# A change to a kernel

A Trainium2 kernel in Tile. Each change is traced through the code before it is run; then its result is given, and at the end why.

## The inputs

The reference program's inputs, by name, type and shape:

~~~text
x: float32 [6250, 256]
src: int32 [200000]
dst: int32 [200000]
L0_gnn_W: float32 [256, 256]
L0_gnn_b: float32 [256]
L0_mix_Wqkv: float32 [768, 256]
L0_mix_ln1_g: float32 [256]
L0_mix_ln1_b: float32 [256]
L0_mix_W1: float32 [256, 256]
L0_mix_b1: float32 [256]
L0_mix_W2: float32 [256, 256]
L0_mix_b2: float32 [256]
L0_mix_ln2_g: float32 [256]
L0_mix_ln2_b: float32 [256]
L0_ffn_gate_w: float32 [256, 8]
L0_ffn_gate_b: float32 [8]
L0_ffn_w1: float32 [8, 256, 1024]
L0_ffn_b1: float32 [8, 1024]
L0_ffn_w2: float32 [8, 1024, 256]
L0_ffn_b2: float32 [8, 256]
~~~

## The kernel

This version passes the check below. Parts that the changes do not touch are left out, as marked.

~~~python
from contextlib import ExitStack
import concourse.bass as bass
import concourse.tile as tile
from concourse import mybir
from concourse._compat import with_exitstack
F32 = mybir.dt.float32
BF16 = mybir.dt.bfloat16
I32 = mybir.dt.int32
U16 = mybir.dt.uint16
AF = mybir.ActivationFunctionType
OP = mybir.AluOpType
AX = mybir.AxisListType
PSUM = bass.MemoryType.PSUM
DRAM = bass.MemoryType.DRAM
P = 128
N_NODES = 6250
N_EDGES = 200000
D = 256
NB = 49
TAIL = N_NODES - (NB - 1) * P
NT = (N_EDGES + P - 1) // P
LAST = N_EDGES - (NT - 1) * P
NC = (NT + P - 1) // P
SE = 64
LP, LR = 125, 25
LN = 8
SN, ST = 112, 7
SW = 384
TRASH = 6400
AGR = TRASH + P
ND = (NB + 1) // 2
NDC = ND // 5
GN = 6
NG = 22
HID = NB * GN // 2
NGB = NB // 2
EB = 34
NGT = NGB * EB
NGC = (NGT + P - 1) // P
# ... lines 40 to 45 stand in the diff
CAP = 977
SLOTS = N_EXP * CAP
NCT = (CAP + P - 1) // P
EPS = 1e-5
FAR = 1.0e6
@with_exitstack
def graph_block_kernel(
    ctx: ExitStack,
    tc: tile.TileContext,
    x, src, dst, gnn_w, gnn_b, wqkv_t, ln1_g, ln1_b, w1_t, b1_c, w2_t, b2, ln2_g, ln2_b,
    gate_w, gate_b, fw1, fb1_c, fw2, fb2, out,
):
    nc = tc.nc
    V = nc.vector
    def rows(t):
        return P if t < NB - 1 else TAIL
    def node_rows(ap, t0, n):
        r = rows(t0)
        return ap[t0 * P:t0 * P + n * r, :].rearrange("(t p) d -> p t d", p=r)
    fours = [(t, 4) for t in range(0, NB - 1, 4)] + [(NB - 1, 1)]
    twos = [(t, 2) for t in range(0, NB - 1, 2)] + [(NB - 1, 1)]
    const = ctx.enter_context(tc.tile_pool(name="const", bufs=1))
    keep = ctx.enter_context(tc.tile_pool(name="keep", bufs=1))
    dram = ctx.enter_context(tc.tile_pool(name="dram", bufs=1, space=DRAM))
    def iota(pool, shape, name, pattern, base=0, mult=0, dtype=F32):
        o = pool.tile(shape, dtype, name=name)
        nc.gpsimd.iota(o, pattern=pattern, base=base, channel_multiplier=mult,
                       allow_small_or_imprecise_dtypes=True)
        return o
    g_dram = dram.tile([N_NODES, 3 * D], BF16, name="g_dram")
    agg = dram.tile([AGR, D], F32, name="agg")
    deg_dram = dram.tile([AGR, 1], F32, name="deg_dram")
    q_dram = dram.tile([len(twos), P, 2, 2 * P], F32, name="q_dram")
    xbuf = dram.tile([SLOTS, ROW], F32, name="xbuf")
    main = ExitStack()
    lists = main.enter_context(tc.tile_pool(name="lists", bufs=1))
    idx = lists.tile([P, NGC * P], I32, name="idx")
    rel = lists.tile([P, NGC * P], F32, name="rel")
    hiT = lists.tile([P, NDC, 2, 5 * NG], F32, name="hiT")
    loT = lists.tile([P, NDC, 2, 5 * NG], F32, name="loT")
    big = main.enter_context(tc.tile_pool(name="big", bufs=1))
    xs3 = big.tile([P, NB, 3 * D], BF16, name="xs3")
    xv = xs3.bitcast(F32)
    wpool = main.enter_context(tc.tile_pool(name="wts", bufs=1))
    mx = main.enter_context(tc.tile_pool(name="mx", bufs=1))
    mps = main.enter_context(tc.tile_pool(name="mmps", bufs=3, space=PSUM))
    early = ExitStack()
    raw = early.enter_context(tc.tile_pool(name="raw", bufs=1, side="right"))
    rwx = ExitStack()
    rw = rwx.enter_context(tc.tile_pool(name="raww", bufs=2, side="right"))
    rps = early.enter_context(tc.tile_pool(name="rawps", bufs=1, space=PSUM))
    kps = early.enter_context(tc.tile_pool(name="kvps", bufs=1, space=PSUM))
    LE = LR * SE
# ... lines 99 to 111 stand in the diff
    V.tensor_scalar(ident, jp, 0.0, None, op0=OP.is_equal)
    identb = const.tile([P, P], BF16, name="identb")
    V.tensor_copy(identb, ident)
    upto = const.tile([P, P], F32, name="upto")
    V.tensor_scalar(upto, jp, 0.0, None, op0=OP.is_ge)
    ones = const.tile([P, P], F32, name="ones")
    V.memset(ones, 1.0)
    pid = iota(const, [P, NB], "pid", [[P, NB]], mult=1)
    valid = const.tile([P, NB], F32, name="valid")
    V.tensor_scalar(valid, pid, float(N_NODES) - 0.5, None, op0=OP.is_lt)
    iota8 = iota(const, [P, N_EXP], "iota8", [[1, N_EXP]])
    iota8p = const.tile([P, N_EXP], F32, name="iota8p")
    V.tensor_scalar(iota8p, iota8, float(N_EXP), None, op0=OP.add)
    rowb = iota(const, [P, P], "rowb", [[1, P]], dtype=BF16)
    hib = iota(const, [P, NB * GN], "hib", [[1, NB * GN]], base=-HID, dtype=BF16)
    nz = SLOTS // P
    blank = raw.tile([P, nz, 2], F32, name="blank")
    V.memset(blank[:, :, 0:1], 0.0)
    V.memset(blank[:, :, 1:2].bitcast(I32), int(FAR))
    zeros = raw.tile([P, D], F32, name="zeros")
    V.memset(zeros, 0.0)
    mv = keep.tile([P, NB, 2], F32, name="mv")
    rstd = keep.tile([P, NB], F32, name="rstd")
    nmr = keep.tile([P, NB], F32, name="nmr")
    dinv = keep.tile([P, NB], F32, name="dinv")
    kvb = keep.tile([P, 2, 132], F32, name="kvb")
    base = keep.tile([P, N_EXP], F32, name="base")
    V.memset(base, 0.0)
    mstat = keep.tile([P, 6, 2], F32, name="mstat")
    V.memset(mstat, 1.0)
    def rsqrt(pool, o, v, add, name, bufs=1):
        r, w = v.shape
        def t(k):
            return pool.tile([P, w], F32, name=f"rs_{k}{name}", tag=f"rs_{k}{name}", bufs=bufs)[:r]
        h, s, y = t("h"), t("s"), t("y")
        V.tensor_scalar(h, v, add, -0.5, op0=OP.add, op1=OP.mult)
        V.tensor_scalar(y.bitcast(I32), h.bitcast(I32), -0.5, float(0x5F3759DF - 2 ** 22 - 2 ** 30),
                        op0=OP.mult, op1=OP.add)
        for k in range(3):
            V.tensor_mul(s, y, y)
            V.tensor_mul(s, s, h)
            V.scalar_tensor_tensor(o if k == 2 else y, s, 1.5, y, op0=OP.add, op1=OP.mult)
    def bank():
        return mps.tile([P, 512], F32, name="mm", tag="mm")
    def pair(tag, bufs, name):
        return mx.tile([P, 2, D], F32, name=name, tag=tag, bufs=bufs)
    def turn(s, r, n):
        tp = bank().rearrange("p (c m) -> p c m", c=2)
        for c in range(2):
# ... lines 161 to 205 stand in the diff
    V.tensor_scalar(p16, p16i, float(LN), None, op0=OP.mult)
    off16 = iota(raw, [P, P], "off16", [[1, P]])
    V.tensor_scalar(off16, off16, p16, None, op0=OP.subtract)
    grp = iota(raw, [P, ST], "grp", [[-16, ST]], mult=1)
# ... lines 210 to 326 stand in the diff
    V.tensor_scalar(selg, pg, pid[:, 0:1], None, op0=OP.is_equal)
    sel5 = raw.tile([P, 5, 5, NG], F32, name="sel5")
    V.memset(sel5, 0.0)
    for b in range(5):
        V.tensor_copy(sel5[:, b, b, :], selg)
    W = 5 * NG
# ... lines 333 to 388 stand in the diff
    gate_s = load_w(gate_w, N_EXP, "gate_s")
    b1_s = wpool.tile([P, 2], F32, name="b1_s")
    nc.sync.dma_start(b1_s, b1_c)
    g1_c = columns(ln1_g, "g1_c")
    be1_c = columns(ln1_b, "be1_c")
    gnn_b_s = spread(gnn_b, wpool, "gnn_b_s")
    ln1_g_s = spread(ln1_g, wpool, "ln1_g_s")
    lb_s = spread(ln1_b, wpool, "lb_s")
# ... lines 397 to 491 stand in the diff
        with tc.tile_pool(name="gp", bufs=1, side="right") as gp:
            def gbank(name, w=P):
                return rps.tile([P, 512], F32, name=name, tag="et_ps", bufs=2)[:, :w]
            di = gp.tile([P, NC, P], I32, name="di")
            si = gp.tile([P, NC, P], I32, name="si")
            nc.gpsimd.iota(di[:, NC - 1, :], pattern=[[1, P]], base=TRASH, channel_multiplier=0)
            V.memset(si[:, NC - 1, :], 0)
            for d, ap in ((di, dst), (si, src)):
                end = (NC - 1) * P * P
                nc.sync.dma_start(d[:, :NC - 1, :], ap[:end].rearrange("(c p e) -> p c e", p=P, e=P))
                w = (N_EDGES - end) // P
                nc.sync.dma_start(d[:w, NC - 1, :], ap[end:end + w * P].rearrange("(p e) -> p e", e=P))
                nc.sync.dma_start(d[w:w + 1, NC - 1, :LAST], ap[end + w * P:].rearrange("(p e) -> p e", p=1))
            nc.sync.dma_start(agg[N_NODES:N_NODES + 2 * P, :].rearrange("(t p) d -> p t d", p=P),
                              zeros.unsqueeze(1).to_broadcast([P, 2, D]))
            nc.sync.dma_start(agg[N_NODES + 2 * P:AGR, :], zeros[:AGR - N_NODES - 2 * P, :])
            trash = gp.tile([P, 1], F32, name="trash")
            V.tensor_scalar(trash, pid[:, 0:1], float(TRASH), None, op0=OP.add)
            dc = gp.tile([P, P], F32, name="dc")
            sc = gp.tile([P, P], I32, name="sc")
            def turned(c):
                for s, o in ((di, dc), (si, sc)):
                    cf = gp.tile([P, P], F32, name="cf", tag="dg")
                    V.tensor_copy(cf, s[:, c, :])
                    ct_ps = gbank("ct_ps")
                    nc.tensor.transpose(ct_ps, cf, ident)
                    V.tensor_copy(o, ct_ps)
            def merged(i):
# ... lines 520 to 528 left out
                V.scalar_tensor_tensor(fore, jp, 0.0, eq, op0=OP.is_lt, op1=OP.mult)
                rep = gp.tile([P, 1], F32, name="rep", tag="rep")
                V.tensor_reduce(rep, fore, AX.X, OP.add)
                V.tensor_scalar(rep, rep, 0.0, None, op0=OP.is_equal)
                to = gp.tile([P, 1], F32, name="to", tag="to")
                V.tensor_scalar(to, cur, trash, rep, op0=OP.subtract, op1=OP.mult)
                V.tensor_scalar(to, to, trash, None, op0=OP.add)
                toi = gp.tile([P, 1], I32, name="toi", tag="toi")
# ... lines 537 to 539 left out
            for c in range(NC):
                turned(c)
                with tc.For_i(0, P, 1) as i:
                    eq, toi = merged(i)
                    ct = gp.tile([P, 1], F32, name="ct", tag="ct")
                    V.tensor_reduce(ct, eq, AX.X, OP.add)
                    nc.gpsimd.indirect_dma_start(
                        out=deg_dram, out_offset=bass.IndirectOffsetOnAxis(ap=toi, axis=0),
                        in_=ct, in_offset=None, compute_op=OP.add)
# ... lines 549 to 555 stand in the diff
                    eq, toi = merged(i)
                    gi = gp.tile([P, 1], I32, name="gi", tag="gi")
                    V.tensor_copy(gi, sc[:, bass.ds(i, 1)])
                    g3 = gp.tile([P, 3 * D], BF16, name="g3", tag="g3")
                    nc.gpsimd.indirect_dma_start(
                        out=g3, out_offset=None, in_=g_dram,
                        in_offset=bass.IndirectOffsetOnAxis(ap=gi, axis=0))
# ... lines 563 to 566 left out
                        nc.tensor.matmul(sp_, eb, g3[:, h * D:(h + 1) * D], start=(h == 0), stop=(h == 2))
                    sm = gp.tile([P, D], F32, name="smg", tag="smg")
                    V.tensor_copy(sm, sp_)
                    nc.gpsimd.indirect_dma_start(
                        out=agg, out_offset=bass.IndirectOffsetOnAxis(ap=toi, axis=0),
                        in_=sm, in_offset=None, compute_op=OP.add)
            for t0, n in fours:
# ... lines 574 to 580 stand in the diff
    with tc.tile_pool(name="ga", bufs=GB, side="right") as ga, \
            tc.tile_pool(name="de", bufs=2, side="right") as de, \
            tc.tile_pool(name="gaps", bufs=2, space=PSUM) as gps, \
            tc.tile_pool(name="deps", bufs=1, space=PSUM) as dps, \
            tc.tile_pool(name="bups", bufs=2, space=PSUM) as bps, \
            tc.manual_schedule():
        sums = {}
        there = set()
        scatters = []
        def put_sum(t, ps):
            gi = t // 2
            if gi not in sums:
                sums[gi] = pair("G", 3, "ag")
            nc.scalar.copy(sums[gi][:, t % 2, :], ps)
# ... lines 595 to 607 left out
        def dense():
# ... lines 609 to 611 left out
            for u in range(ND + 1):
                for p in range(half):
# ... lines 614 to 626 left out
                    if made is not None:
                        uu, pp, oh = made
                        for i in range(2):
                            g = 2 * pp + i
                            w = GN if g < NG - 2 else 4
                            at = GN * g if g < NG - 1 else P - 4
# ... lines 633 to 671 left out
        def small(shape, name, bufs=2, dtype=F32):
# ... lines 673 to 744 left out
            def load(gi):
                if gi < NGR:
                    t0, n = twos[gi]
                    r = rows(t0)
                    xts[gi] = pair("X", 4, "xt")
                    nc.sync.dma_start(xts[gi][:r, :n, :], node_rows(x, t0, n))
                    qs[gi] = pair("Q", 2, "q")
                    nc.sync.dma_start(qs[gi][:, :, :n * r], q_dram[gi, :, :, :n * r])
# ... lines 753 to 816 left out
                    slot = slots[c] = mx.tile([P, 2, ROW], F32, name="slot", tag="slot", bufs=3)
# ... lines 818 to 912 left out
        G, Dn, S = gather(), dense(), rounds()
# ... lines 914 to 1033 left out
~~~

## The check

Each version is built for the chip and then run in the instruction-level simulator with its race detector on. The run must end, and the outputs must be finite and agree with the reference within bounds. A version can fail by a data race, a semaphore race, a deadlock, NaN or inf, wrong values, a read of memory that it has not written, or a refusal by the build. The simulator fills memory that was never written with NaN and refuses most reads of bytes that still belong to an earlier tile. Tile gives a tile its slot at its first write; tiles of one tag take their slots in the order in which the code first writes them, while other ready work may be reordered; a deadlock over slots is found when the kernel is built. The race detector takes semaphore waits and drains, with what follows from them, as order. Queue order serves between TensorE's matmuls and transposes, except in the row-tile case below; on another engine it does not order a compute instruction's write after an earlier compute instruction's read, whatever the distance. It also counts as data races, when nothing orders them, two engines on one PSUM bank and 32-partition quadrant, reads included; two matmuls from different row tiles of one tiling mode into one bank and quadrant; and two Pool instructions in which different Q7 cores both read or both write the same 16 partitions, the cores being counted from each operand's start partition. A wait on an engine's compute instruction covers its earlier compute instructions. Most reads of SBUF or PSUM bytes last written under another tensor's name are refused, padding included.

## Change 1, to the kernel above

~~~diff
--- before.py
+++ after.py
@@ -40,6 +40,8 @@
 GB = 11
 LAG = 8
 SIDE = 0.56
+NX = 6
+FIRST = 1.2
 ROW = 2 * D + 2
 N_EXP = 8
 DFF = 1024
@@ -99,13 +101,21 @@
     dl = raw.tile([LP, LE], I32, name="dl")
     for p0, p1 in ((0, 32), (32, 64), (64, 96), (96, LP)):
         nc.sync.dma_start(dl[p0:p1], dst[p0 * LE:p1 * LE].rearrange("(p e) -> p e", e=LE))
+    V.memset(xv[:, NB - 1, :], 0.0)
+    def load_w(ap, o, name, pool=wpool):
+        w = pool.tile([P, 2, o], F32, name=name)
+        nc.sync.dma_start(w, ap.rearrange("(c p) o -> p c o", p=P))
+        return w
+    def load_x(t0, n):
+        nc.sync.dma_start(xv[:rows(t0), t0:t0 + n, :D], node_rows(x, t0, n))
+    for f in fours[:2]:
+        load_x(*f)
+    wqkv_s = load_w(wqkv_t, 3 * D, "wqkv_s", raw)
+    for f in fours[2:]:
+        load_x(*f)
     nx = raw.tile([LP, 1], I32, name="nx")
     V.memset(nx, 9999)
     nc.sync.dma_start(nx[:LP - 1], dst[LE:].rearrange("(p e) -> p e", e=LE)[:, 0:1])
-    V.memset(xv[:, NB - 1, :], 0.0)
-    for t0, n in fours:
-        r = rows(t0)
-        nc.scalar.dma_start(xv[:r, t0:t0 + n, :D], node_rows(x, t0, n))
     reps = iota(raw, [P, SN * ST], "reps", [[LN, SN * ST]], dtype=mybir.dt.int16)
     jp = iota(const, [P, P], "jp", [[1, P]], mult=-1, dtype=I32)
     ident = const.tile([P, P], F32, name="ident")
@@ -161,45 +171,11 @@
             for i in range(n):
                 nc.tensor.transpose(tp[:, c, i * r:(i + 1) * r], s[:r, i, c * P:(c + 1) * P], ident[:r, :r])
         return tp
-    lastf = raw.tile([LP, LR], F32, name="lastf")
-    V.tensor_copy(lastf, dl[:, SE - 1::SE])
     oneb = raw.tile([P, 1], BF16, name="oneb")
     V.memset(oneb, 1.0)
-    cr_ps = rps.tile([P, 512], F32, name="cr_ps")
-    for g in range(LR):
-        lt = rw.tile([LP, SN * ST], BF16, name="lt", tag="lt", bufs=2)
-        V.tensor_scalar(lt, reps[:LP], lastf[:, g:g + 1], None, op0=OP.is_gt)
-        for k in range(ST):
-            nc.tensor.matmul(cr_ps[:SN, k:k + 1], lt[:, k * SN:(k + 1) * SN], oneb[:LP],
-                             start=(g == 0 and k == 0), stop=(g == LR - 1 and k == ST - 1))
-    at0 = raw.tile([SN, ST], F32, name="at0")
-    V.tensor_scalar(at0, cr_ps[:SN, :ST], float(SE), float(N_EDGES - SW), op0=OP.mult, op1=OP.min)
-    at0i = raw.tile([SN, ST], I32, name="at0i")
-    V.tensor_copy(at0i, at0)
-    one_by_one = (dst.rearrange("(n o) -> n o", o=1), src.rearrange("(n o) -> n o", o=1))
     nodef = iota(raw, [P, LN, ST], "nodef", [[1, LN], [LN * SN, ST]], mult=LN)
     negn = raw.tile([P, LN, ST], F32, name="negn")
     V.tensor_scalar(negn, nodef, -1.0, 0.5, op0=OP.mult, op1=OP.add)
-    cnt = raw.tile([SN, LN, ST], F32, name="cnt")
-    for k in range(ST):
-        er = rw.tile([SN, SW], I32, name="er", tag="er", bufs=3)
-        nc.gpsimd.indirect_dma_start(
-            out=er, out_offset=None, in_=one_by_one[0],
-            in_offset=bass.IndirectOffsetOnAxis(ap=at0i[:, k:k + 1], axis=0))
-        for i in range(LN):
-            if k % 2 == 0:
-                jr = rw.tile([SN, SW], BF16, name="jr", tag="jr", bufs=1)
-                V.tensor_scalar(jr, er, nodef[:SN, i, k:k + 1], None, op0=OP.is_lt, op1=OP.add,
-                                accum_out=cnt[:, i, k:k + 1])
-            else:
-                ja = rw.tile([SN, SW], BF16, name="ja", tag="ja", bufs=1)
-                nc.scalar.activation(ja, er, AF.Sign, bias=negn[:SN, i, k:k + 1],
-                                     accum_out=cnt[:, i, k:k + 1])
-    V.tensor_scalar(cnt[:, :, 1::2], cnt[:, :, 1::2], -0.5, float(SW // 2), op0=OP.mult, op1=OP.add)
-    full = raw.tile([SN, ST], F32, name="full")
-    V.tensor_scalar(full, at0, float(N_EDGES - SW) - 0.5, None, op0=OP.is_lt)
-    V.scalar_tensor_tensor(full, cnt[:, LN - 1, :], float(SW) - 0.5, full, op0=OP.is_ge, op1=OP.mult)
-    V.tensor_tensor(cnt, cnt, at0.unsqueeze(1).to_broadcast([SN, LN, ST]), op=OP.add)
     p16i = iota(raw, [P, 1], "p16i", [[0, 1]], mult=1, dtype=I32)
     V.tensor_scalar(p16i, p16i, 15, None, op0=OP.bitwise_and)
     p16 = raw.tile([P, 1], F32, name="p16")
@@ -210,117 +186,25 @@
     grp2 = raw.tile([P, ST], F32, name="grp2")
     V.tensor_scalar(grp2, grp, 0.0, None, op0=OP.is_ge)
     V.scalar_tensor_tensor(grp, grp, 15.5, grp2, op0=OP.is_lt, op1=OP.mult)
-    mask = raw.tile([SN, LN * ST, ST], F32, name="mask")
-    V.tensor_tensor(mask, cnt.rearrange("p i k -> p (i k)").unsqueeze(2).to_broadcast([SN, LN * ST, ST]),
-                    grp[:SN].unsqueeze(1).to_broadcast([SN, LN * ST, ST]), op=OP.mult)
-    sm_ps = rps.tile([P, 512], F32, name="sm_ps")
-    be_ps = cr_ps[:, 64:64 + NB]
-    for i in range(LN):
-        pick = rw.tile([P, P], F32, name="pick", tag="pick")
-        V.tensor_scalar(pick, off16, float(i), None, op0=OP.is_equal)
-        nc.tensor.matmul(be_ps, pick[:SN], mask[:, i * ST:(i + 1) * ST, :].rearrange("p k c -> p (k c)"),
-                         start=(i == 0), stop=(i == LN - 1))
-    begin = raw.tile([P, NB + 1], F32, name="begin")
-    V.memset(begin[:, NB:], float(N_EDGES))
-    V.tensor_copy(begin[:, :NB], be_ps)
     nxt = raw.tile([P, P], F32, name="nxt")
     V.tensor_scalar(nxt, jp, -1.0, None, op0=OP.is_equal)
     wrap = raw.tile([P, P], F32, name="wrap")
     V.tensor_scalar(wrap, jp, float(P - 1), None, op0=OP.is_equal)
-    nx_ps = sm_ps[:, :NB]
-    nc.tensor.matmul(nx_ps, nxt, begin[:, :NB], start=True, stop=False)
-    nc.tensor.matmul(nx_ps, wrap, begin[:, 1:], start=False, stop=True)
-    deg = raw.tile([P, NB], F32, name="deg")
-    V.tensor_tensor(deg, nx_ps, begin[:, :NB], op=OP.subtract)
-    rsqrt(raw, dinv, deg, 1.0, "d")
-    V.memset(mv, 0.0)
-    for t in range(NB):
-        r = rows(t)
-        six = rw.tile([P, 6], F32, name="six", tag="six", bufs=4)
-        V.bn_stats(six[:r], xv[:r, t, :D])
-        V.bn_aggr(mv[:r, t, :], six[:r])
-    rsqrt(raw, rstd, mv[:, :, 1], EPS, "x")
-    V.scalar_tensor_tensor(nmr, mv[:, :, 0], -1.0, rstd, op0=OP.mult, op1=OP.mult)
-    def four(name):
-        t = mx.tile([P, 2 * ROW], F32, name=name, tag="slot", bufs=3)
-        return t[:, :4 * D].rearrange("p (t d) -> p t d", d=D)
-    def in_parts(t0, n, xs):
-        r = rows(t0)
-        part = [xs3[:r, t0:t0 + n, c * D:(c + 1) * D] for c in range(3)]
-        nc.scalar.copy(part[0], xs[:r, :n, :])
-        rest = four("rest")
-        V.tensor_tensor(rest[:r, :n, :], xs[:r, :n, :], part[0], op=OP.subtract)
-        nc.scalar.copy(part[1], rest[:r, :n, :])
-        V.tensor_tensor(part[2], rest[:r, :n, :], part[1], op=OP.subtract)
-    def graph_rows(load):
-        w = raw.tile([P, NB], F32, name="w", tag="w")
-        V.tensor_mul(w, rstd, dinv)
-        nb = raw.tile([P, NB], F32, name="nb", tag="nb")
-        V.scalar_tensor_tensor(nb, mv[:, :, 0], -1.0, w, op0=OP.mult, op1=OP.mult)
-        for t0, n in fours:
-            r = rows(t0)
-            if load:
-                nc.sync.dma_start(xv[:r, t0:t0 + n, :D], node_rows(x, t0, n))
-            xs = four("xs")
-            for i in range(n):
-                t = t0 + i
-                if i % 2 == 0:
-                    V.tensor_scalar(xs[:r, i, :], xv[:r, t, :D], mv[:r, t, 0:1], w[:r, t:t + 1],
-                                    op0=OP.subtract, op1=OP.mult)
-                else:
-                    nc.scalar.activation(xs[:r, i, :], xv[:r, t, :D], AF.Identity,
-                                         bias=nb[:r, t:t + 1], scale=w[:r, t:t + 1])
-            in_parts(t0, n, xs)
-            nc.sync.dma_start(node_rows(g_dram, t0, n), xs3[:r, t0:t0 + n, :])
-            if load:
-                nc.sync.dma_start(node_rows(agg, t0, n), xs[:r, :n, :])
-    graph_rows(False)
     sel0 = raw.tile([P, P], F32, name="sel0")
     V.tensor_scalar(sel0, ones, pid[:, 0:1], None, op0=OP.mult)
     V.tensor_scalar(sel0, sel0, 0.0, None, op0=OP.is_equal)
-    fb_ps = sm_ps[:, 64:64 + NGB]
-    nc.tensor.matmul(fb_ps, sel0, begin[:, 1:2 * NGB:2], start=True, stop=True)
-    fb = raw.tile([P, NGB], F32, name="fb")
-    V.tensor_copy(fb, fb_ps)
-    fd = raw.tile([P, NGB], F32, name="fd")
-    V.tensor_copy(fd[:, 0:1], fb[:, 0:1])
-    V.tensor_tensor(fd[:, 1:], fb[:, 1:], fb[:, :NGB - 1], op=OP.subtract)
     past = iota(raw, [P, NGC, NGB], "past", [[P, NGC], [-EB, NGB]], mult=1)
     V.tensor_scalar(past, past, 0.0, None, op0=OP.is_ge)
     nth = raw.tile([P, NGC], F32, name="nth")
     V.tensor_reduce(nth, past, AX.X, OP.add)
-    V.tensor_tensor(past, past, fd.unsqueeze(1).to_broadcast([P, NGC, NGB]), op=OP.mult)
-    gst = raw.tile([P, NGC], F32, name="gst")
-    V.tensor_reduce(gst, past, AX.X, OP.add)
     rid = iota(raw, [P, NGC], "rid", [[P, NGC]], mult=1)
     goff = raw.tile([P, NGC], F32, name="goff")
     V.scalar_tensor_tensor(goff, nth, -float(EB), rid, op0=OP.mult, op1=OP.add)
     V.tensor_scalar(goff, goff, float(EB), float(P), op0=OP.add, op1=OP.mult)
-    V.tensor_add(gst, gst, goff)
+    nfirst = raw.tile([P, NGC], F32, name="nfirst")
+    V.tensor_scalar(nfirst, nth, 2.0 * P, -float(P), op0=OP.mult, op1=OP.add)
     gov = raw.tile([P, NGC], F32, name="gov")
     V.tensor_scalar(gov, rid, float(NGT) - 0.5, None, op0=OP.is_lt)
-    V.scalar_tensor_tensor(gov, gst, float(N_EDGES - P) + 0.5, gov, op0=OP.is_gt, op1=OP.mult)
-    gsi = raw.tile([P, NGC], I32, name="gsi")
-    V.tensor_scalar(gsi, gst, float(N_EDGES - P), None, op0=OP.min)
-    nfirst = raw.tile([P, NGC], F32, name="nfirst")
-    V.tensor_scalar(nfirst, nth, 2.0 * P, -float(P), op0=OP.mult, op1=OP.add)
-    for c0 in range(0, NGC, 4):
-        m = min(4, NGC - c0)
-        et = [rps.tile([P, 512], F32, name="et_ps", tag="et_ps", bufs=2) for _ in range(2)]
-        for c in range(c0, c0 + m):
-            for o, a, e, f in zip(("gd", "gs"), one_by_one, et, (nfirst, None)):
-                w = rw.tile([P, P], I32, name=o, tag=o)
-                nc.gpsimd.indirect_dma_start(
-                    out=w, out_offset=None, in_=a,
-                    in_offset=bass.IndirectOffsetOnAxis(ap=gsi[:, c:c + 1], axis=0))
-                wf = w.bitcast(F32)
-                if f is None:
-                    V.tensor_copy(wf, w)
-                else:
-                    V.tensor_scalar(wf, w, f[:, c:c + 1], None, op0=OP.subtract)
-                nc.tensor.transpose(e[:, (c - c0) * P:(c - c0 + 1) * P], wf, ident)
-        for o, e in zip((rel, idx), et):
-            nc.scalar.copy(o[:, c0 * P:(c0 + m) * P], e[:, :m * P])
     pg = iota(raw, [P, NG], "pg", [[GN, NG]])
     V.tensor_scalar(pg[:, NG - 1:], pg[:, NG - 1:], -2.0, None, op0=OP.add)
     selg = raw.tile([P, NG], F32, name="selg")
@@ -333,56 +217,28 @@
     size = raw.tile([P, 1], F32, name="size")
     V.tensor_scalar(size, pid[:, 0:1], float(GN * (NG - 2)) - 0.5, -2.0, op0=OP.is_gt, op1=OP.mult)
     V.tensor_scalar(size, size, float(GN), None, op0=OP.add)
-    picked = []
-    for k, (v, w) in enumerate(((begin, NDC), (pid, NDC), (size, 1))):
-        o = sm_ps[:W, 128 + 16 * k:128 + 16 * k + w]
-        for b in range(5):
-            rhs = v if w == 1 else v[:, 2 * b:NB:10]
-            nc.tensor.matmul(o, sel5[:, b].rearrange("p a g -> p (a g)"), rhs, start=(b == 0), stop=(b == 4))
-        t = raw.tile([P, w], F32, name=f"picked{k}")
-        V.tensor_copy(t[:W], o)
-        picked.append(t)
-    first, node0, gsize = picked
-    ei = raw.tile([P, NDC], I32, name="ei")
-    V.tensor_scalar(ei[:W], first[:W], float(N_EDGES - 2 * P), None, op0=OP.min)
-    vend = raw.tile([P, NDC], F32, name="vend")
-    for c in range(NDC):
-        wd, ws, hs = (rw.tile([P, 2 * P], I32, name=o, tag=o) for o in ("wd", "ws", "hs"))
-        for o, a in zip((wd, ws), one_by_one):
-            nc.gpsimd.indirect_dma_start(
-                out=o[:W], out_offset=None, in_=a,
-                in_offset=bass.IndirectOffsetOnAxis(ap=ei[:W, c:c + 1], axis=0))
-        kf = wd.bitcast(F32)
-        V.tensor_scalar(kf[:W], wd[:W], node0[:W, c:c + 1], None, op0=OP.subtract)
-        vl = rw.tile([P, 2 * P], F32, name="vl", tag="vl")
-        V.tensor_scalar(vl[:W], kf[:W], 0.0, None, op0=OP.is_ge)
-        V.scalar_tensor_tensor(vl[:W], kf[:W], gsize[:W], vl[:W], op0=OP.is_lt, op1=OP.mult)
-        V.tensor_copy(vend[:W, c:c + 1], vl[:W, 2 * P - 1:])
-        V.tensor_scalar(hs[:W], ws[:W], 7, None, op0=OP.arith_shift_right)
-        V.tensor_scalar(ws[:W], ws[:W], P - 1, None, op0=OP.bitwise_and)
-        V.scalar_tensor_tensor(kf[:W], hs[:W], float(GN), kf[:W], op0=OP.mult, op1=OP.add)
-        V.scalar_tensor_tensor(kf[:W], kf[:W], -float(HID + 200), vl[:W], op0=OP.add, op1=OP.mult)
-        V.tensor_scalar(kf[:W], kf[:W], 200.0, None, op0=OP.add)
-        lf = hs.bitcast(F32)
-        V.tensor_copy(lf[:W], ws[:W])
-        for v, o in ((kf, hiT), (lf, loT)):
-            et_ps = rps.tile([P, 512], F32, name="et_ps", tag="et_ps", bufs=2)
-            for h in range(2):
-                nc.tensor.transpose(et_ps[:, h * W:(h + 1) * W], v[:W, h * P:(h + 1) * P], ident[:W, :W])
-            nc.scalar.copy(o[:, c].rearrange("p h g -> p (h g)"), et_ps[:, :2 * W])
-    def load_w(ap, o, name, pool=wpool):
-        w = pool.tile([P, 2, o], F32, name=name)
-        nc.sync.dma_start(w, ap.rearrange("(c p) o -> p c o", p=P))
-        return w
-    def spread(ap, pool, name, n=D, tag=""):
-        w = pool.tile([P, n], F32, name=name, tag=tag or name)
+    hmask = raw.tile([P, 4, 32], F32, name="hmask")
+    nc.gpsimd.iota(hmask, pattern=[[-32, 4], [0, 32]], base=0, channel_multiplier=1,
+                   allow_small_or_imprecise_dtypes=True)
+    hm2 = raw.tile([P, 4, 32], F32, name="hm2")
+    V.tensor_scalar(hm2, hmask, 0.0, None, op0=OP.is_ge)
+    V.scalar_tensor_tensor(hmask, hmask, 31.0, hm2, op0=OP.is_le, op1=OP.mult)
+    vas = []
+    for i in range(2):
+        va = raw.tile([P, 2, 129], F32, name=f"va{i}")
+        V.memset(va[:, :, 128:129], 1.0)
+        vas.append(va)
+    V.memset(mv, 0.0)
+    odd = raw.tile([P, 6], F32, name="odd")
+    V.memset(odd, 0.0)
+    def spread(ap, pool, name, n=D):
+        w = pool.tile([P, n], F32, name=name)
         nc.sync.dma_start(w, bass.AP(tensor=ap.tensor, offset=ap.offset, ap=[[0, P], [1, n]]))
         return w
     def columns(ap, name):
         w = wpool.tile([P, 2], F32, name=name)
         nc.sync.dma_start(w, ap.rearrange("(c p) -> p c", p=P))
         return w
-    wqkv_s = load_w(wqkv_t, 3 * D, "wqkv_s", raw)
     gnn_w_s = load_w(gnn_w, D, "gnn_w_s")
     w1_s = load_w(w1_t, D, "w1_s")
     w2_s = load_w(w2_t, D, "w2_s")
@@ -397,95 +253,361 @@
     ln2_g_s = spread(ln2_g, wpool, "ln2_g_s")
     ln2_b_s = spread(ln2_b, wpool, "ln2_b_s")
     gate_b_s = spread(gate_b, wpool, "gate_b_s", N_EXP)
-    hmask = raw.tile([P, 4, 32], F32, name="hmask")
-    nc.gpsimd.iota(hmask, pattern=[[-32, 4], [0, 32]], base=0, channel_multiplier=1,
-                   allow_small_or_imprecise_dtypes=True)
-    hm2 = raw.tile([P, 4, 32], F32, name="hm2")
-    V.tensor_scalar(hm2, hmask, 0.0, None, op0=OP.is_ge)
-    V.scalar_tensor_tensor(hmask, hmask, 31.0, hm2, op0=OP.is_le, op1=OP.mult)
     b2_s = spread(b2, raw, "b2_s")
-    V.tensor_add(lb_s, lb_s, b2_s)
-    vas = []
-    for i in range(2):
-        va = raw.tile([P, 2, 129], F32, name=f"va{i}")
-        V.memset(va[:, :, 128:129], 1.0)
-        vas.append(va)
     kv_ps = kps.tile([P, 2, 132], F32, name="kv_ps")
+    cr_ps = rps.tile([P, 512], F32, name="cr_ps")
+    sm_ps = rps.tile([P, 512], F32, name="sm_ps")
+    one_by_one = (dst.rearrange("(n o) -> n o", o=1), src.rearrange("(n o) -> n o", o=1))
+    begin = raw.tile([P, NB + 1], F32, name="begin")
+    V.memset(begin[:, NB:], float(N_EDGES))
+    normed_to = [0]
+    def x_stats(t1):
+        while normed_to[0] < t1:
+            t0 = normed_to[0]
+            normed_to[0] = min(NB, t0 + 8)
+            yield from some_stats(t0, normed_to[0])
+    def some_stats(t0, t1):
+        for t in range(t0, t1):
+            r = rows(t)
+            six = rw.tile([P, 6], F32, name="six", tag="six", bufs=4)
+            V.bn_stats(six[:r], xv[:r, t, :D])
+            V.bn_aggr(mv[:r, t, :], six[:r])
+            yield
+        rsqrt(raw, rstd[:, t0:t1], mv[:, t0:t1, 1], EPS, f"x{t0}")
+        V.scalar_tensor_tensor(nmr[:, t0:t1], mv[:, t0:t1, 0], -1.0, rstd[:, t0:t1], op0=OP.mult, op1=OP.mult)
+        yield
+    def four(name):
+        t = mx.tile([P, 2 * ROW], F32, name=name, tag="slot", bufs=3)
+        return t[:, :4 * D].rearrange("p (t d) -> p t d", d=D)
+    def in_parts(t0, n, xs):
+        r = rows(t0)
+        part = [xs3[:r, t0:t0 + n, c * D:(c + 1) * D] for c in range(3)]
+        nc.scalar.copy(part[0], xs[:r, :n, :])
+        yield
+        rest = four("rest")
+        V.tensor_tensor(rest[:r, :n, :], xs[:r, :n, :], part[0], op=OP.subtract)
+        yield
+        nc.scalar.copy(part[1], rest[:r, :n, :])
+        yield
+        V.tensor_tensor(part[2], rest[:r, :n, :], part[1], op=OP.subtract)
+    def row_weights():
+        w = raw.tile([P, NB], F32, name="w", tag="w")
+        V.tensor_mul(w, rstd, dinv)
+        nb = raw.tile([P, NB], F32, name="nb", tag="nb")
+        V.scalar_tensor_tensor(nb, mv[:, :, 0], -1.0, w, op0=OP.mult, op1=OP.mult)
+        return w, nb
+    def graph_rows(t0, n, w, nb, load):
+        r = rows(t0)
+        if load:
+            nc.sync.dma_start(xv[:r, t0:t0 + n, :D], node_rows(x, t0, n))
+        xs = four("xs")
+        for i in range(n):
+            t = t0 + i
+            if i % 2 == 0:
+                V.tensor_scalar(xs[:r, i, :], xv[:r, t, :D], mv[:r, t, 0:1], w[:r, t:t + 1],
+                                op0=OP.subtract, op1=OP.mult)
+            else:
+                nc.scalar.activation(xs[:r, i, :], xv[:r, t, :D], AF.Identity,
+                                     bias=nb[:r, t:t + 1], scale=w[:r, t:t + 1])
+        yield
+        yield from in_parts(t0, n, xs)
+        nc.sync.dma_start(node_rows(g_dram, t0, n), xs3[:r, t0:t0 + n, :])
+        if load:
+            nc.sync.dma_start(node_rows(agg, t0, n), xs[:r, :n, :])
+        yield
+    def all_of(g):
+        for _ in g:
+            pass
+    found = {}
+    def search():
+        lastf = raw.tile([LP, LR], F32, name="lastf")
+        V.tensor_copy(lastf, dl[:, SE - 1::SE])
+        for g in range(LR):
+            lt = rw.tile([LP, SN * ST], BF16, name="lt", tag="lt", bufs=2)
+            V.tensor_scalar(lt, reps[:LP], lastf[:, g:g + 1], None, op0=OP.is_gt)
+            for k in range(ST):
+                nc.tensor.matmul(cr_ps[:SN, k:k + 1], lt[:, k * SN:(k + 1) * SN], oneb[:LP],
+                                 start=(g == 0 and k == 0), stop=(g == LR - 1 and k == ST - 1))
+            if g % 3 == 2:
+                yield
+        at0 = raw.tile([SN, ST], F32, name="at0")
+        V.tensor_scalar(at0, cr_ps[:SN, :ST], float(SE), float(N_EDGES - SW), op0=OP.mult, op1=OP.min)
+        at0i = raw.tile([SN, ST], I32, name="at0i")
+        V.tensor_copy(at0i, at0)
+        ers = []
+        def window(k):
+            er = rw.tile([SN, SW], I32, name="er", tag="er", bufs=4)
+            nc.gpsimd.indirect_dma_start(
+                out=er, out_offset=None, in_=one_by_one[0],
+                in_offset=bass.IndirectOffsetOnAxis(ap=at0i[:, k:k + 1], axis=0))
+            ers.append(er)
+        for k in range(4):
+            window(k)
+        yield from x_stats(24)
+        cnt = raw.tile([SN, LN, ST], F32, name="cnt")
+        for k in range(0, ST, 2):
+            for i in range(LN):
+                jr = rw.tile([SN, SW], BF16, name="jr", tag="jr", bufs=1)
+                V.tensor_scalar(jr, ers[k], nodef[:SN, i, k:k + 1], None, op0=OP.is_lt, op1=OP.add,
+                                accum_out=cnt[:, i, k:k + 1])
+                if k + 1 < ST:
+                    ja = rw.tile([SN, SW], BF16, name="ja", tag="ja", bufs=1)
+                    nc.scalar.activation(ja, ers[k + 1], AF.Sign, bias=negn[:SN, i, k + 1:k + 2],
+                                         accum_out=cnt[:, i, k + 1:k + 2])
+                if i % 2:
+                    yield
+            for kk in (k + 4, k + 5):
+                if kk < ST:
+                    window(kk)
+        V.tensor_scalar(cnt[:, :, 1::2], cnt[:, :, 1::2], -0.5, float(SW // 2), op0=OP.mult, op1=OP.add)
+        full = found["full"] = raw.tile([SN, ST], F32, name="full")
+        V.tensor_scalar(full, at0, float(N_EDGES - SW) - 0.5, None, op0=OP.is_lt)
+        V.scalar_tensor_tensor(full, cnt[:, LN - 1, :], float(SW) - 0.5, full, op0=OP.is_ge, op1=OP.mult)
+        V.tensor_tensor(cnt, cnt, at0.unsqueeze(1).to_broadcast([SN, LN, ST]), op=OP.add)
+        mask = raw.tile([SN, LN * ST, ST], F32, name="mask")
+        V.tensor_tensor(mask, cnt.rearrange("p i k -> p (i k)").unsqueeze(2).to_broadcast([SN, LN * ST, ST]),
+                        grp[:SN].unsqueeze(1).to_broadcast([SN, LN * ST, ST]), op=OP.mult)
+        be_ps = cr_ps[:, 64:64 + NB]
+        for i in range(LN):
+            pick = rw.tile([P, P], F32, name="pick", tag="pick")
+            V.tensor_scalar(pick, off16, float(i), None, op0=OP.is_equal)
+            nc.tensor.matmul(be_ps, pick[:SN], mask[:, i * ST:(i + 1) * ST, :].rearrange("p k c -> p (k c)"),
+                             start=(i == 0), stop=(i == LN - 1))
+        yield
+        V.tensor_copy(begin[:, :NB], be_ps)
+        nx_ps = sm_ps[:, :NB]
+        nc.tensor.matmul(nx_ps, nxt, begin[:, :NB], start=True, stop=False)
+        nc.tensor.matmul(nx_ps, wrap, begin[:, 1:], start=False, stop=True)
+        yield
+        deg = raw.tile([P, NB], F32, name="deg")
+        V.tensor_tensor(deg, nx_ps, begin[:, :NB], op=OP.subtract)
+        rsqrt(raw, dinv, deg, 1.0, "d")
+        yield
+    def edge_lists():
+        fb_ps = sm_ps[:, 64:64 + NGB]
+        nc.tensor.matmul(fb_ps, sel0, begin[:, 1:2 * NGB:2], start=True, stop=True)
+        fb = raw.tile([P, NGB], F32, name="fb")
+        V.tensor_copy(fb, fb_ps)
+        fd = raw.tile([P, NGB], F32, name="fd")
+        V.tensor_copy(fd[:, 0:1], fb[:, 0:1])
+        V.tensor_tensor(fd[:, 1:], fb[:, 1:], fb[:, :NGB - 1], op=OP.subtract)
+        V.tensor_tensor(past, past, fd.unsqueeze(1).to_broadcast([P, NGC, NGB]), op=OP.mult)
+        gst = raw.tile([P, NGC], F32, name="gst")
+        V.tensor_reduce(gst, past, AX.X, OP.add)
+        V.tensor_add(gst, gst, goff)
+        V.scalar_tensor_tensor(gov, gst, float(N_EDGES - P) + 0.5, gov, op0=OP.is_gt, op1=OP.mult)
+        gsi = raw.tile([P, NGC], I32, name="gsi")
+        V.tensor_scalar(gsi, gst, float(N_EDGES - P), None, op0=OP.min)
+        picked = []
+        for k, (v, w) in enumerate(((begin, NDC), (pid, NDC), (size, 1))):
+            o = sm_ps[:W, 128 + 16 * k:128 + 16 * k + w]
+            for b in range(5):
+                rhs = v if w == 1 else v[:, 2 * b:NB:10]
+                nc.tensor.matmul(o, sel5[:, b].rearrange("p a g -> p (a g)"), rhs, start=(b == 0), stop=(b == 4))
+            t = raw.tile([P, w], F32, name=f"picked{k}")
+            V.tensor_copy(t[:W], o)
+            picked.append(t)
+        first, node0, gsize = picked
+        ei = raw.tile([P, NDC], I32, name="ei")
+        V.tensor_scalar(ei[:W], first[:W], float(N_EDGES - 2 * P), None, op0=OP.min)
+        yield
+        def gathered(c):
+            return [rw.tile([P, P], I32, name=o, tag=o) for o in ("gd", "gs")]
+        def fetch(tiles, r, at):
+            for w, a in zip(tiles, one_by_one):
+                nc.gpsimd.indirect_dma_start(out=w[:r], out_offset=None, in_=a,
+                                             in_offset=bass.IndirectOffsetOnAxis(ap=at, axis=0))
+        got = {}
+        def ask(c):
+            if c < NGC:
+                got[c] = [rw.tile([P, P], I32, name=o, tag=o) for o in ("gd", "gs")]
+                fetch(got[c], P, gsi[:, c:c + 1])
+            elif c < NGC + NDC:
+                d = c - NGC
+                got[c] = [rw.tile([P, 2 * P], I32, name=o, tag=o) for o in ("wd", "ws")]
+                fetch(got[c], W, ei[:W, d:d + 1])
+        vend = found["vend"] = raw.tile([P, NDC], F32, name="vend")
+        ask(0)
+        ask(1)
+        yield
+        yield
+        et = None
+        for c in range(NGC):
+            if c % 4 == 0:
+                et = [rps.tile([P, 512], F32, name="et_ps", tag="et_ps", bufs=2) for _ in range(2)]
+            gd, gs = got.pop(c)
+            gf, gf2 = gd.bitcast(F32), gs.bitcast(F32)
+            V.tensor_scalar(gf, gd, nfirst[:, c:c + 1], None, op0=OP.subtract)
+            V.tensor_copy(gf2, gs)
+            yield
+            for e, w in zip(et, (gf, gf2)):
+                nc.tensor.transpose(e[:, c % 4 * P:(c % 4 + 1) * P], w, ident)
+            ask(c + 2)
+            yield
+            if c % 4 == 3 or c == NGC - 1:
+                for o, e in zip((rel, idx), et):
+                    nc.scalar.copy(o[:, (c - c % 4) * P:(c + 1) * P], e[:, :(c % 4 + 1) * P])
+                yield
+        for c in range(NDC):
+            wd, ws = got.pop(NGC + c)
+            hs = rw.tile([P, 2 * P], I32, name="hs", tag="hs")
+            kf = wd.bitcast(F32)
+            V.tensor_scalar(kf[:W], wd[:W], node0[:W, c:c + 1], None, op0=OP.subtract)
+            vl = rw.tile([P, 2 * P], F32, name="vl", tag="vl", bufs=1)
+            V.tensor_scalar(vl[:W], kf[:W], 0.0, None, op0=OP.is_ge)
+            V.scalar_tensor_tensor(vl[:W], kf[:W], gsize[:W], vl[:W], op0=OP.is_lt, op1=OP.mult)
+            V.tensor_copy(vend[:W, c:c + 1], vl[:W, 2 * P - 1:])
+            yield
+            V.tensor_scalar(hs[:W], ws[:W], 7, None, op0=OP.arith_shift_right)
+            V.tensor_scalar(ws[:W], ws[:W], P - 1, None, op0=OP.bitwise_and)
+            V.scalar_tensor_tensor(kf[:W], hs[:W], float(GN), kf[:W], op0=OP.mult, op1=OP.add)
+            yield
+            V.scalar_tensor_tensor(kf[:W], kf[:W], -float(HID + 200), vl[:W], op0=OP.add, op1=OP.mult)
+            V.tensor_scalar(kf[:W], kf[:W], 200.0, None, op0=OP.add)
+            lf = hs.bitcast(F32)
+            V.tensor_copy(lf[:W], ws[:W])
+            yield
+            for v, o in ((kf, hiT), (lf, loT)):
+                et_ps = rps.tile([P, 512], F32, name="et_ps", tag="et_ps", bufs=2)
+                for h in range(2):
+                    nc.tensor.transpose(et_ps[:, h * W:(h + 1) * W], v[:W, h * P:(h + 1) * P], ident[:W, :W])
+                nc.scalar.copy(o[:, c].rearrange("p h g -> p (h g)"), et_ps[:, :2 * W])
+            ask(NGC + c + 2)
+            yield
+        V.scalar_tensor_tensor(vend[:W], first[:W], float(N_EDGES - 2 * P) - 0.5, vend[:W], op0=OP.is_lt, op1=OP.mult)
+    def checked():
+        hl = LE // 2
+        for i, w in ((0, hl), (1, hl - 1)):
+            sh = rw.tile([LP, hl], BF16, name="sh", tag="sh", bufs=1)
+            V.tensor_tensor(sh[:, :w], dl[:, i * hl:i * hl + w], dl[:, i * hl + 1:i * hl + w + 1], op=OP.is_gt)
+            if w < hl:
+                V.tensor_tensor(sh[:, w:], dl[:, LE - 1:], nx, op=OP.is_gt)
+            V.tensor_reduce(odd[:LP, 5 * i:5 * i + 1], sh, AX.X, OP.add)
+            yield
+        V.tensor_reduce(odd[:W, 1:2], found["vend"][:W], AX.X, OP.add)
+        V.tensor_reduce(odd[:SN, 2:3], found["full"], AX.X, OP.add)
+        V.tensor_reduce(odd[:, 3:4], gov, AX.X, OP.add)
+        wide = raw.tile([1, NGB], F32, name="wide")
+        V.tensor_tensor(wide, begin[:1, 2:2 * NGB + 1:2], begin[:1, 1:2 * NGB:2], op=OP.subtract)
+        V.tensor_scalar(wide, wide, float(EB * P) + 0.5, None, op0=OP.is_gt)
+        V.tensor_reduce(odd[:1, 4:5], wide, AX.X, OP.add)
+        yield
+    def first_chain():
+        yield from search()
+        yield from x_stats(NB)
+        w, nb = row_weights()
+        lists = edge_lists()
+        live = True
+        for f in fours:
+            for _ in graph_rows(*f, w, nb, False):
+                yield
+                if live:
+                    live = next(lists, "end") != "end"
+        if live:
+            yield from lists
+        yield from checked()
     def blanks(t, n):
         r = min(P, SLOTS - t * P)
         slots = xbuf[t * P:t * P + n * r, :].rearrange("(t p) d -> p t d", p=r)
         for c in range(2):
             nc.sync.dma_start(slots[:, :, c * D:(c + 1) * D], zeros[:r].unsqueeze(1).to_broadcast([r, n, D]))
         nc.sync.dma_start(slots[:, :, 2 * D:], blank[:r, :n, :])
-    def first_pass(gi):
-        t0, n = twos[gi]
-        r = rows(t0)
-        nn = n * r
-        xt = pair("X", 4, "xt")
-        nc.sync.dma_start(xt[:r, :n, :], node_rows(x, t0, n))
-        xn = pair("S", 3, "xn")
-        for i in range(n):
-            nc.scalar.activation(xn[:r, i, :], xt[:r, i, :], AF.Identity,
-                                 bias=nmr[:r, t0 + i:t0 + i + 1], scale=rstd[:r, t0 + i:t0 + i + 1])
-        tp = turn(xn, r, n)
-        xnt = pair("B", 4, "xnt")
-        nc.scalar.copy(xnt[:, :, :nn], tp[:, :, :nn])
-        qp = bank().rearrange("p (c m) -> p c m", c=2)
-        for g in range(2):
-            for c in range(2):
-                nc.tensor.matmul(qp[:, g, :nn], wqkv_s[:, c, g * P:(g + 1) * P], xnt[:, c, :nn],
-                                 start=(c == 0), stop=(c == 1))
-        ex = pair("Q", 2, "ex")
-        nc.scalar.activation(ex[:, :, :nn], qp[:, :, :nn], AF.Exp)
-        re = pair("G", 3, "re")
-        nc.scalar.activation(re[:, :, :nn], qp[:, :, :nn], AF.Relu)
-        V.scalar_tensor_tensor(ex[:, :, :nn], ex[:, :, :nn], 1.0, re[:, :, :nn], op0=OP.min, op1=OP.add)
-        nc.sync.dma_start(q_dram[gi, :, :, :nn], ex[:, :, :nn])
-        for i in range(n):
-            t = t0 + i
-            kp = bank()
-            for c in range(2):
-                nc.tensor.matmul(kp[:r, :], xnt[:, c, i * r:i * r + r], wqkv_s[:, c, D:3 * D],
-                                 start=(c == 0), stop=(c == 1))
-            ek = rw.tile([P, D], F32, name="ek", tag="ek", bufs=1)
-            nc.scalar.activation(ek[:r], kp[:r, :D], AF.Exp)
-            rk = rw.tile([P, D], F32, name="rk", tag="rk", bufs=1)
-            nc.scalar.activation(rk[:r], kp[:r, :D], AF.Relu)
-            va = vas[t % 2]
-            nc.scalar.copy(va[:r, :, 0:128], kp[:r, D:].rearrange("p (g m) -> p g m", g=2))
-            V.scalar_tensor_tensor(ek[:r], ek[:r], 1.0, rk[:r], op0=OP.min, op1=OP.add)
+    def first_passes():
+        NGR = len(twos)
+        xts, xnts = {}, {}
+        late = []
+        def load(gi):
+            if NX <= gi < NGR:
+                t0, n = twos[gi]
+                xts[gi] = pair("X", 4, "xt")
+                nc.sync.dma_start(xts[gi][:rows(t0), :n, :], node_rows(x, t0, n))
+        def normed(gi):
+            t0, n = twos[gi]
+            r = rows(t0)
+            all_of(x_stats(t0 + n))
+            xn = pair("S", 3, "xn")
+            for i in range(n):
+                v = xts[gi][:r, i, :] if gi >= NX else xv[:r, t0 + i, :D]
+                nc.scalar.activation(xn[:r, i, :], v, AF.Identity,
+                                     bias=nmr[:r, t0 + i:t0 + i + 1], scale=rstd[:r, t0 + i:t0 + i + 1])
+            return xn
+        def turned(gi, xn):
+            t0, n = twos[gi]
+            tp = turn(xn, rows(t0), n)
+            xnts[gi] = pair("B", 4, "xnt")
+            nc.scalar.copy(xnts[gi][:, :, :n * rows(t0)], tp[:, :, :n * rows(t0)])
+        def outer(t, r, ek, va):
             for g in range(2):
                 nc.tensor.matmul(kv_ps[:, g, :129], ek[:r, g * P:(g + 1) * P], va[:r, g, :],
                                  start=(t == 0 and g == 0), stop=(t == NB - 1 and g == 1))
-    for gi in range(len(twos)):
-        first_pass(gi)
-        z0, z1 = (nz * k // (len(twos) - 1) for k in (gi, gi + 1))
-        blanks(*((z0, z1 - z0) if gi < len(twos) - 1 else (nz, 1)))
-    for g in range(2):
-        V.tensor_tensor(kvb[:, g, 0:128], kv_ps[:, g, 0:128], hmask.rearrange("p a b -> p (a b)"), op=OP.mult)
-        V.tensor_scalar(kvb[:, g, 128:132], hmask[:, :, 0], kv_ps[:, g, 128:129], None, op0=OP.mult)
-    odd = raw.tile([P, 6], F32, name="odd")
-    V.memset(odd, 0.0)
-    hl = LE // 2
-    for i, w in ((0, hl), (1, hl - 1)):
-        sh = rw.tile([LP, hl], BF16, name="sh", tag="sh", bufs=1)
-        V.tensor_tensor(sh[:, :w], dl[:, i * hl:i * hl + w], dl[:, i * hl + 1:i * hl + w + 1], op=OP.is_gt)
-        if w < hl:
-            V.tensor_tensor(sh[:, w:], dl[:, LE - 1:], nx, op=OP.is_gt)
-        V.tensor_reduce(odd[:LP, 5 * i:5 * i + 1], sh, AX.X, OP.add)
-    V.tensor_reduce(odd[:W, 1:2], vend[:W], AX.X, OP.add)
-    V.tensor_reduce(odd[:SN, 2:3], full, AX.X, OP.add)
-    V.tensor_reduce(odd[:, 3:4], gov, AX.X, OP.add)
-    wide = raw.tile([1, NGB], F32, name="wide")
-    V.tensor_tensor(wide, begin[:1, 2:2 * NGB + 1:2], begin[:1, 1:2 * NGB:2], op=OP.subtract)
-    V.tensor_scalar(wide, wide, float(EB * P) + 0.5, None, op0=OP.is_gt)
-    V.tensor_reduce(odd[:1, 4:5], wide, AX.X, OP.add)
-    odd_ps = sm_ps[:, 192:198]
-    nc.tensor.matmul(odd_ps, ones, odd, start=True, stop=True)
-    bad = raw.tile([1, 1], F32, name="bad")
-    V.tensor_reduce(bad, odd_ps[:1], AX.X, OP.add)
-    badi = raw.tile([1, 1], I32, name="badi")
-    V.tensor_scalar(badi, bad, 0.5, None, op0=OP.is_gt)
+        turned(0, normed(0))
+        yield
+        for gi in range(NGR):
+            t0, n = twos[gi]
+            r = rows(t0)
+            nn = n * r
+            load(gi + 3)
+            xnt = xnts.pop(gi)
+            qp = bank().rearrange("p (c m) -> p c m", c=2)
+            for g in range(2):
+                for c in range(2):
+                    nc.tensor.matmul(qp[:, g, :nn], wqkv_s[:, c, g * P:(g + 1) * P], xnt[:, c, :nn],
+                                     start=(c == 0), stop=(c == 1))
+            ex = pair("Q", 2, "ex")
+            nc.scalar.activation(ex[:, :, :nn], qp[:, :, :nn], AF.Exp)
+            re = pair("G", 3, "re")
+            nc.scalar.activation(re[:, :, :nn], qp[:, :, :nn], AF.Relu)
+            xn = normed(gi + 1) if gi + 1 < NGR else None
+            yield
+            if late:
+                outer(*late.pop())
+            V.scalar_tensor_tensor(ex[:, :, :nn], ex[:, :, :nn], 1.0, re[:, :, :nn], op0=OP.min, op1=OP.add)
+            nc.sync.dma_start(q_dram[gi, :, :, :nn], ex[:, :, :nn])
+            for i in range(n):
+                kp = bank()
+                for c in range(2):
+                    nc.tensor.matmul(kp[:r, :], xnt[:, c, i * r:i * r + r], wqkv_s[:, c, D:3 * D],
+                                     start=(c == 0), stop=(c == 1))
+                ek = rw.tile([P, D], F32, name="ek", tag="ek", bufs=1)
+                nc.scalar.activation(ek[:r], kp[:r, :D], AF.Exp)
+                rk = rw.tile([P, D], F32, name="rk", tag="rk", bufs=1)
+                nc.scalar.activation(rk[:r], kp[:r, :D], AF.Relu)
+                va = vas[i]
+                nc.scalar.copy(va[:r, :, 0:128], kp[:r, D:].rearrange("p (g m) -> p g m", g=2))
+                yield
+                V.scalar_tensor_tensor(ek[:r], ek[:r], 1.0, rk[:r], op0=OP.min, op1=OP.add)
+                if i == 0 and xn is not None:
+                    turned(gi + 1, xn)
+                late.append((t0 + i, r, ek, va))
+                yield
+                if i == 0 and n > 1:
+                    outer(*late.pop())
+            z0, z1 = (nz * k // (NGR - 1) for k in (gi, gi + 1))
+            blanks(*((z0, z1 - z0) if gi < NGR - 1 else (nz, 1)))
+        outer(*late.pop())
+        yield
+    with tc.manual_schedule():
+        all_of(x_stats(8))
+        V.tensor_add(lb_s, lb_s, b2_s)
+        F, C = first_passes(), first_chain()
+        f = c = 0
+        live = [True, True]
+        while any(live):
+            if live[1]:
+                live[1] = next(C, "end") != "end"
+                c += 1
+            while live[0] and (f < FIRST * c or not live[1]):
+                live[0] = next(F, "end") != "end"
+                f += 1
+        for g in range(2):
+            V.tensor_tensor(kvb[:, g, 0:128], kv_ps[:, g, 0:128], hmask.rearrange("p a b -> p (a b)"), op=OP.mult)
+            V.tensor_scalar(kvb[:, g, 128:132], hmask[:, :, 0], kv_ps[:, g, 128:129], None, op0=OP.mult)
+        odd_ps = sm_ps[:, 192:198]
+        nc.tensor.matmul(odd_ps, ones, odd, start=True, stop=True)
+        bad = raw.tile([1, 1], F32, name="bad")
+        V.tensor_reduce(bad, odd_ps[:1], AX.X, OP.add)
+        badi = raw.tile([1, 1], I32, name="badi")
+        V.tensor_scalar(badi, bad, 0.5, None, op0=OP.is_gt)
     rwx.close()
     flag = nc.values_load(badi[0:1, 0:1], min_val=0, max_val=1)
     with tc.If(flag == 1):
@@ -549,7 +671,9 @@
             dg2 = gp.tile([P, AGR // P], F32, name="dg2")
             nc.sync.dma_start(dg2, deg_dram.rearrange("(t p) o -> p (t o)", p=P))
             rsqrt(gp, dinv, dg2[:, :NB], 1.0, "g")
-            graph_rows(True)
+            w, nb = row_weights()
+            for f in fours:
+                all_of(graph_rows(*f, w, nb, True))
             for c in range(NC):
                 turned(c)
                 with tc.For_i(0, P, 1) as i:
@@ -574,7 +698,7 @@
                 r = rows(t0)
                 xs = four("xs")
                 nc.sync.dma_start(xs[:r, :n, :], node_rows(agg, t0, n))
-                in_parts(t0, n, xs)
+                all_of(in_parts(t0, n, xs))
             V.memset(rel, -1.0)
             V.memset(hiT, 400.0)
     early.close()
~~~

### Trace

1. The diff, hunk by hunk.
- Constants: `NX = 6`, `FIRST = 1.2`.
- Loads: the `xv` loads move to `nc.sync`, `wqkv_s` is loaded between them, and `nx` comes after.
- The search (`lt`, `er`, `cnt`, `cr_ps`) moves into `search()`; tag `er` goes from 3 to 4 buffers.
- `begin`, `deg`, the statistics and `graph_rows` become generators; `rstd` and `nmr` are formed in blocks of 8 tiles.
- The edge lists (`gd`, `gs`, `wd`, `ws`, `hs`, `vl`, `et_ps`, `sm_ps`) move into `edge_lists()` with a prefetch of two; `vl` drops to 1 buffer; a new last line masks `vend`.
- `hmask`, `vas`, the `mv` memset and `odd` move earlier; `spread` loses `tag`.
- `first_passes()` reads `xv` directly for `gi < NX`, and defers `outer` through `late`; tags `X`, `S`, `B`, `Q`, `G`, `ek`, `rk`, `mm`, bank `kv_ps`.
- Both chains are interleaved under `tc.manual_schedule()`.
- The fallback branch wraps the generators in `all_of`.

2. Pace. Each round does one `next(C)`, then F runs until `f >= 1.2 c`. F yields once at the start, then 1 + 2n = 5 times per pair of tiles. Group `gi` starts at f = 2 + 5 gi.

3. Is `xv` overwritten before F reads it? `xv` is `xs3` bitcast; `in_parts` writes `xs3[:r, t0:t0 + n, ...]` over the raw x. F reads `xv[:r, t0 + i, :D]` for gi 0 to 5. `normed(5)` is issued in the first step of gi = 4, f = 22, so c = 18. `search()` yields 41 times in the `g` loop alone (g = 2, 5, ..., 122) before any `graph_rows`. The reads precede the overwrite by a wide margin in code order.

4. `xts` for gi ≥ 6. `load(gi + 3)` at gi = 3 loads 6, and `normed(6)` runs at gi = 5. At the top of gi, tile gi+3 is allocated while gi+1 and gi+2 are unread: 3 of 4 `X` slots. The last, 24, is loaded at gi = 21 and read at gi = 23.

5. Shared state `normed_to`. `x_stats` sets `normed_to[0] = min(NB, t0 + 8)` before it issues `some_stats`, which yields after every tile. If C is suspended inside a block, F's `all_of(x_stats(t0 + n))` sees the block as done. Does F then read `nmr`, `rstd` before they are written? `normed(g)` needs 2g + 2 and runs at f = 2 + 5(g − 1).
- Start: 8.
- `normed(4)` needs 10, f = 17: F completes the block, 16.
- `normed(8)` needs 18, f = 37, c = 31: F completes it, 24.
- C reaches `x_stats(24)` at its 42nd step; `normed_to` is 24, so nothing is issued and nothing yields.
- `normed(12)` at f = 57 gives 32; `normed(16)` at f = 77 gives 40.

6. The later call `x_stats(NB)`. After the 41 yields, the count loop gives 4 values of k × 4 yields = 16, total 57, then three more yields: 58, 59, 60. Step c = 61 enters `x_stats(NB)`. After c = 60, f = 72. So `normed(16)` at f = 77 has not run: step 5 listed it too early. At c = 61 `normed_to` is 32.

7. C at step 61 sets `normed_to` to 40 and issues tile 32, then yields. Tiles 32 to 39 take steps 61 to 68; `rsqrt(raw, rstd[:, 32:40], ...)` and the `nmr[:, 32:40]` line are issued at step 69. F's progress: c = 61 gives f = 74 (73.2), c = 62 gives 75 (74.4), c = 63 gives 76 (75.6), c = 64 gives 77 (76.8). Step f = 77 is 2 + 5·15, the first step of gi = 15, which holds `xn = normed(gi + 1)`.

8. `normed(16)` has t0 = 32, n = 2. `x_stats(34)` tests `40 < 34`, false, and issues nothing. The activation then reads `bias=nmr[:r, 32:33]`, `scale=rstd[:r, 32:33]` at c = 64, five C steps before their first write. `keep.tile([P, NB], F32, name="rstd")` and `nmr` have no memset; `mv` has one. Columns 0 to 31 are written, columns 32 to 39 are not. Dependencies come from the access history in code order, so the read has no writer to wait on, and the later write is ordered after it. A miscount by a step or two changes nothing: the window of c = 61 to 68 covers f = 73 to 82. The read of unwritten bytes is certain on every schedule.

9. It repeats. `normed(17)`, f = 82, falls at c = 68 (81.6), still before step 69: columns 34, 35. Step 70 sets 48, with the write at step 78; `normed(20)` needs columns 40, 41 at f = 97, c = 81, which is after it. Block 48 is written at step 80.

10. What follows from step 8. The check lists a read of unwritten memory as a failure of its own. Both tiles already have slots from earlier writes, so the columns hold either bytes of no tensor, filled with NaN, or refused bytes. If the read is let through, NaN enters `xn`, `q_dram[16]` and `kv_ps`, and through `kvb` every node.

11. Could a slot deadlock come first, at the build?
- `ek` (1 buffer): `outer` of i = 0 is issued before the i = 1 tile is allocated; `outer` of i = 1 is issued in the next group before its `ek`. The order holds, and `vas[i]` follows the same pattern.
- `er` (4): windows 4, 5 come after the reads of 0, 1; window 6 after 2, 3.
- `gd`, `gs` (2): `ask(c + 2)` follows the transposes that read c.
- `wd`, `ws` (2): NGC = ⌈816/128⌉ = 7, NDC = 5; tiles 7, 8 are asked at c = 5, 6, and `ask(NGC + c + 2)` follows the last reads.
- `slot` (3): `xs` and `rest` are live together; the next `xs` takes the third.
- `et_ps` (2): both copied out before the next pair. `B`: two live of 4.
No cycle shows in these lines.

12. PSUM. `mm` 3 + `cr_ps` + `sm_ps` + `et_ps` 2 + `kv_ps` (1056 bytes, 1 bank) = 8 banks, the full count. The Trainium skill, "PSUM — Partial Sum Buffer", says a starting matmul clears the written bits of its whole bank on the 32-partition quadrants that it writes. `kv_ps` has its own bank and one start, at t = 0, g = 0. Groups in `sm_ps` are each closed before the next start.

13. Space and values. `er` gains 1536 bytes, `vl` loses 1024, and seven `rsqrt` names add at most 3 × 32 bytes each; the total cannot be formed from the printed lines. The new `vend` mask only zeroes flags for windows clamped at the end of the edge list, and `checked()` reads it after `lists` is exhausted.

14. Weighing. No build refusal or deadlock follows from the printed lines. The fault met first is the ScalarE read of `nmr[:, 32:34]` and `rstd[:, 32:34]` in `normed(16)`, issued before the block's `rsqrt`, and fixed by code order. The forecast is a read of never-written memory; NaN in the outputs is the second reading of the same fault.

Verdict before the run: it reads memory that it has not written, or goes out of bounds (chance of passing: 4 in 100).

### Result

The version read memory that it had not written, or went out of bounds.

~~~text
RuntimeError: Attempt to read data for sbuf tensor nmr_155 (id: 30) accessed memory that's uninitialized
~~~

## Trying a fix

The message names `nmr` alone (155 and 30 only identify the tensor). Step 8 has the mechanism, but not the place: `search()` loops over `LR` = 25, so it yields 8 times, not 41. At c = 9, `x_stats(24)` raises `normed_to` from 8 to 16 before tile 8 is issued; the block's `nmr` line is due at c = 17. At c = 14, f = 17, `normed(4)` needs 10, finds 16 and reads `nmr[:, 8:9]` unwritten. The change's early count is the fault. The count must follow the `nmr` line, and the second caller must finish the suspended block. One generator shared by all callers supplies both; only moving the count would issue blocks twice.

~~~diff
--- before.py
+++ after.py
@@ -262,9 +262,12 @@
     V.memset(begin[:, NB:], float(N_EDGES))
     normed_to = [0]
+    def all_stats():
+        for t0 in range(0, NB, 8):
+            yield from some_stats(t0, min(NB, t0 + 8))
+    every = all_stats()
     def x_stats(t1):
         while normed_to[0] < t1:
-            t0 = normed_to[0]
-            normed_to[0] = min(NB, t0 + 8)
-            yield from some_stats(t0, normed_to[0])
+            next(every)
+            yield
     def some_stats(t0, t1):
         for t in range(t0, t1):
@@ -276,4 +279,5 @@
         rsqrt(raw, rstd[:, t0:t1], mv[:, t0:t1, 1], EPS, f"x{t0}")
         V.scalar_tensor_tensor(nmr[:, t0:t1], mv[:, t0:t1, 0], -1.0, rstd[:, t0:t1], op0=OP.mult, op1=OP.mult)
+        normed_to[0] = t1
         yield
     def four(name):
~~~

`normed(4)` now issues the rest of block 8 to 15, and `normed(12)` the rest of block 24 to 31, before reading. Each block is issued once, and no tile is added. Recounted, `graph_rows` starts near c = 68, while `normed(5)` reads `xv` at c = 18, so the raw rows survive. The count reaches 49 before the generator would end. A later fault hidden by the early stop is the main risk. Chance of passing: 80 in 100.

The patched version passed the check.

The pass confirms that `normed(4)` and every later `normed` read columns already written, and that the early stop hid no second fault that the check finds; the patched version was not run on a chip. The patch cures the fault and gives up no part of the change: F issues the rest of an open block in one step. One correction: "it yields 8 times" holds for the `g` loop alone, as `search()` yields again later. No other printed place shares the slip.

## Why change 1 failed

The deciding rule comes from the code: instructions are traced in the order the two generators issue them, so a read traced before its writer has nothing to wait on. In the original kernel `rstd` and `nmr` were written whole before the first `first_pass`.

The fault occurs twice. `normed(4)` reads columns 8 and 9 at c = 14, before their write at c = 17. After that, `x_stats(24)` ends with c = 26, the count loop takes steps 27 to 42, and three more yields lead to `x_stats(NB)` at c = 46. It sets 32 and writes columns 24 to 31 at c = 54. `normed(12)`, f = 57, c = 47, and `normed(13)`, f = 62, c = 51, fall before that. `normed(16)`, at c = 64, does not: its block is written at c = 63.

A chip would be harmed too (not run): tiles 8, 9 and 24 to 27 would be normalised with leftover SBUF bytes as bias and scale.

The trace in hindsight. The question in step 5 and the mechanism in steps 7 and 8 decided it; the verdict was right, but the place was not. Step 3's "41 times in the `g` loop alone" is false: `LR` is 25, so 8 times. Its conclusion holds, since `graph_rows` starts at c = 75 in the failing version, after c = 18. False with it are what step 5's list says of the blocks after "Start: 8." (C opens each of them, and F completes none), the totals from 57 on and the `normed_to` of 32 in step 6, and steps 7 to 9 and 14 where they rest on it: `normed(16)` and `normed(17)` read written columns. The first NaN of step 10 would have gone to `q_dram[4]`, not `q_dram[16]`. The message settles step 10's doubt: the read is refused rather than passed on as NaN. Step 10's "through `kvb` every node" rested on left-out lines. The run started, so the build found no slot deadlock (step 11) or lack of space (steps 12, 13).

To carry over. When interleaved generators share a progress counter, check that it advances only after the last write it vouches for has been issued, or that no reader of those bytes can run in between. Count the yields of both chains, from each loop's own bound, to see whether one reads while the other is suspended inside a block already marked done.
